# A change to a kernel

A Trainium2 kernel in raw Bass. Each change is traced through the code before it is run; then its result is given, and at the end why.

## The kernel

This version passes the check below. Parts that the changes do not touch are left out, as marked.

~~~python
from contextlib import ExitStack
import concourse.bass as bass
from concourse import mybir
F32 = mybir.dt.float32
I32 = mybir.dt.int32
ALU = mybir.AluOpType
ACT = mybir.ActivationFunctionType
AX = mybir.AxisListType
P = 128
EPS = 1e-5
BIG = float(2**100)
RECW = 13
R_SRC, R_DST, R_TYPE, R_W, R_POS, R_BIAS = 0, 1, 2, 3, 4, 5
U = 8
PR = 4
AHEAD = 2 * U
GRP = 16
class Link:
    def __init__(self, eng, sem, done=0, turn=None, per_turn=0):
        self.eng, self.sem, self.done, self.turn, self.per_turn, self.n = eng, sem, done, turn, per_turn, 0
    def __call__(self, ins):
        self.n += 1
        ins.then_inc(self.sem, 1)
        at = self.done + self.n
# ... lines 25 to 45 stand in the diff
    E, H = edge_attr.shape
    NREL = rel.shape[0]
    D1, D2, DF = w1.shape[1], w2.shape[1], fc1_w.shape[1]
    DH = D // H
    NB = -(-N // P)
# ... lines 51 to 53 left out
    T = -(-(-(-E // P) + NB - 1) // GRP) * GRP
    TURNS = T // U
# ... lines 56 to 59 left out
    tab_m = nc.dram_tensor("tab_m", (E + P, MW), F32, kind="Internal").ap()
    tab_k = nc.dram_tensor("tab_k", (NB * P, D), F32, kind="Internal").ap()
    tab_v = nc.dram_tensor("tab_v", (NB * P, D), F32, kind="Internal").ap()
    tab_x = nc.dram_tensor("tab_x", (NB * P, D), F32, kind="Internal").ap()
    tab_h1 = nc.dram_tensor("tab_h1", (NB * P, D1), F32, kind="Internal").ap()
    tab_h2 = nc.dram_tensor("tab_h2", (NB * P, D2), F32, kind="Internal").ap()
    with ExitStack() as ctx:
        def sb(name, shape, dt=F32):
            return ctx.enter_context(nc.sbuf_tensor(name, shape, dt))
        def sem(name):
            return ctx.enter_context(nc.semaphore(name))
        X = sb("X", [P, NB * D])
        ACCW = 272
        acc = sb("acc", [P, NB * ACCW])
        Q = sb("Q", [P, NB * D])
        S = sb("S", [P, T * H])
        rec = sb("rec", [P, T * RECW], I32)
        recf = rec[:, :].bitcast(F32)
# ... lines 78 to 80 left out
        WT = sb("WT", [P, 2, NWT * P])
        W1 = sb("W1", [P, 2, D1])
        W2 = sb("W2", [P, D2])
        FC1 = sb("FC1", [D2, DF])
        FC2 = sb("FC2", [P, D])
        REL = sb("REL", [NREL, D])
        BO = {}
# ... lines 88 to 91 left out
        brow = sb("brow", [1, o])
        b12 = sb("b12", [P, D1 + D2])
        wnat = Q[:, 0:NWT * D].rearrange("p (r n) -> p r n", n=D)
        G = sb("G", [P, U, D + 4])
        oh = sb("oh", [P, U, P])
        ohT = sb("ohT", [P, 4, P])
        tyf = sb("tyf", [P, U, NREL])
        workf = sb("work", [P, 4 * (D + H)])
        work = workf[:, :].rearrange("p (s n) -> p s n", s=4)
# ... lines 101 to 103 left out
        gru = sb("gru", [P, 4 * D])
# ... lines 105 to 107 left out
        epsb = sb("epsb", [P, 1])
        ident = sb("ident", [P, P])
        ones = sb("ones", [P, P])
        iota_i = workf[:, 0:512].bitcast(I32)
        iota_f = sb("iota_f", [P, 512])
        dstl = sb("dstl", [P, T])
        bs_row = [sb(f"bs_row{k}", [1, T], I32) for k in range(2)]
# ... lines 115 to 124 left out
        mx = sb("mx", [P, NB * H])
        dinv = sb("dinv", [P, NB])
        A = sb("A", [P, D])
        AT = sb("AT", [P, 2, P])
        XS = sb("XS", [P, D])
# ... lines 130 to 135 stand in the diff
        dg = sb("dg", [P, P])
        sT = sb("sT", [P, P])
        dT = sb("dT", [P, P + 2])
# ... lines 139 to 145 stand in the diff
        recsf = acc[:, 0:(EC + 1) * RECW].rearrange("p (t c) -> p t c", c=RECW)
        in_src = S[:, 0:EC + 1].bitcast(I32)
        in_dst = S[:, EC + 1:2 * (EC + 1)].bitcast(I32)
# ... lines 149 to 157 left out
        PS = [ctx.enter_context(nc.psum_tensor(f"PS{i}", [P, 512], F32)) for i in range(8)]
        block_sems = {}
        def s_(name):
            if name not in block_sems:
                block_sems[name] = sem(name)
            return block_sems[name]
        ld_w, ld_x, ld_e = s_("ld_w"), s_("ld_x"), s_("ld_e")
        blank, consts = s_("blank"), s_("consts")
        wt_t, wt_c = s_("wt_t"), s_("wt_c")
# ... lines 167 to 173 stand in the diff
            return ap.rearrange("(a n) -> a n", a=1)
# ... lines 175 to 181 left out
        NORMS = ["n1", "n2", "n3", "n5"]
# ... lines 183 to 185 left out
        p0 = Pass("take", tab_m, D)
        pk = Pass("keys", tab_k, D)
        pv = Pass("vals", tab_v, D)
        p2 = Pass("msgs", tab_x, D)
        pc1 = Pass("gcn1", tab_h1, D1)
        pc2 = Pass("gcn2", tab_h2, D2)
        ORDER = [pm, pk, pv, p2, pc1, pc2]
        for n, p in enumerate(ORDER):
# ... lines 194 to 199 stand in the diff
        def _(pool):
            pool.memset(ident[:, :], 0.0).then_inc(blank, 1)
# ... lines 202 to 320 left out
        def _(act):
# ... lines 322 to 337 left out
            act.copy(b12[:, :], PS[4][:, 0:D1 + D2]).then_inc(wt_c, 1)
# ... lines 339 to 347 stand in the diff
                    act.wait_ge(s_(name + "_sel"), t + (1 + U - 4))
                    act.copy(ohT[:, r % 4, :], PS[r % 2][:, 0:P]).then_inc(s_(name + "_ohTc"), 1)
# ... lines 350 to 416 stand in the diff
            pe.wait_ge(ld_w, 16 * 19)
# ... lines 418 to 437 left out
            def bias(ps, name, n, off=0):
                pe.matmul(ps, ones[0:1, :], brow[:, BO[name] + off:BO[name] + off + n], start=True, stop=False)
            def times(ps, aT, name, off, n, start, stop=True):
                c0 = WCOL[name] + off
                for c in range(2):
                    last = pe.matmul(ps, aT[:, c, :], WT[:, c, c0:c0 + n],
                                     start=(start and c == 0), stop=(stop and c == 1))
                return last
            def turn2(ps, a):
                pe.transpose(ps[:, 0:P], a[:, 0:P], ident[:, :])
                return pe.transpose(ps[:, P:2 * P], a[:, P:2 * P], ident[:, :])
            def sums(p, types=False):
                def add(t, r, turn):
# ... lines 451 to 453 left out
                    last = pe.matmul(PS[4 + r % PR][:, 0:p.w], oh[:, r, :], G[:, r, :p.w], start=True, stop=True)
                    if types:
                        last = pe.matmul(PS[4 + r % PR][:, D:D + NREL], oh[:, r, :], tyf[:, r, :],
# ... lines 457 to 463 stand in the diff
                    pe.wait_ge(s_(name + "_ohTc"), t + 1)
                    pe.transpose(PS[r % 2][:, 0:P], oh[:, r, :], ident[:, :]).then_inc(s_(name + "_ohT"), 1)
                return stage
            def tile_at(t):
                return pe.value_load(bs_row[0][0:1, bass.ds(t, 1)], min_val=0, max_val=NB - 1)
            def pick_rows(t, r, turn):
# ... lines 470 to 472 left out
                pe.matmul(PS[4 + r % PR][:, 0:D], ohT[:, r % 4, :], X[:, bass.ds(tile * D, D)],
                          start=True, stop=True).then_inc(s_("send_sel"), 1)
# ... lines 475 to 494 stand in the diff
                pe.wait_ge(s_("keys_ohTc"), t + 3)
                pe.wait_ge(pk.used, t + (1 + AHEAD - PR))
# ... lines 497 to 518 stand in the diff
                pe.wait_ge(s_("vals_d"), t + 1)
                pe.matmul(PS[2 + r % 2][:, 0:H], ohT[:, r % 4, :], mx[:, bass.ds(tile * H, H)],
                          start=True, stop=True).then_inc(s_("vals_sel"), 1)
            def sum_values(t, r, turn):
                pe.wait_ge(s_("vals_vp"), t + 1)
                pe.wait_ge(pv.added, t + 1)
                pe.matmul(PS[4 + r % PR][:, 0:D + H], oh[:, r, :], work[:, r % 4, :],
# ... lines 526 to 561 stand in the diff
                pe.transpose(PS[0][:, 0:P], A[:, 0:D1], ident[:, :]).then_inc(s_("n4_aT"), 1)
# ... lines 563 to 580 stand in the diff
            link = Link(dve, lk)
# ... lines 582 to 658 left out
            def onehot(ready, free, ahead):
                def stage(t, r, turn):
                    dve.wait_ge(free, t + (ahead + 1 - U))
                    dve.tensor_scalar(oh[:, r, :], iota_f[:, 0:P], dstl[:, bass.ds(t, 1)], None,
                                      ALU.is_equal).then_inc(ready, 1)
                return stage
            def add_up(p, w, k=0):
                def stage(t, r, turn):
                    tile = dve.value_load(bs_row[k][0:1, bass.ds(t, 1)], min_val=0, max_val=NB - 1)
                    to = acc[:, bass.ds(tile * ACCW, w)]
                    dve.wait_ge(p.used, t + (1 + AHEAD))
                    dve.wait_ge(p.added, t + PR)
                    dve.tensor_tensor(to, to, PS[4 + r % PR][:, 0:w], ALU.add).then_inc(p.added, 1)
                return stage
            def types(t, r, turn):
                dve.wait_ge(p2.used, t + (AHEAD + 1 - U))
                dve.tensor_scalar(tyf[:, r, :], iota_f[:, 0:NREL],
# ... lines 676 to 682 stand in the diff
                dve.bn_aggr(mv[:, 0:2], stats[:, 0:6]).then_inc(s_("var"), 1)
                dve.wait_ge(s_("std"), b + (NORMS.index(name) * NB + 1))
                lkn(dve.reciprocal(mv[:, 3:4], mv[:, 2:3]))
                return dve.tensor_scalar(to, Y[:, :], mv[:, 0:1], mv[:, 3:4], ALU.subtract, ALU.mult)
            def message(t, r, turn):
                dve.wait_ge(pm.used, t + (1 + AHEAD - U))
                dve.wait_ge(s_("send_sel"), t + (1 + U))
                dve.tensor_scalar(G[:, r, 0:D], PS[4 + r % PR][:, 0:D], recf[:, bass.ds(t * RECW + R_W, 1)],
                                  None, ALU.mult).then_inc(pm.added, 1)
# ... lines 692 to 698 stand in the diff
                dve.tensor_scalar(oh[:, r, :], iota_f[:, 0:P], G[:, r, D:MW],
# ... lines 700 to 721 stand in the diff
                dve.wait_ge(s_("keys_sel"), t + (1 + U))
                dve.wait_ge(pk.rows[r], turn * 16 + (pk.base + 16))
# ... lines 724 to 726 left out
            def score(t, r, turn):
                dve.wait_ge(pk.used, t + (1 + AHEAD))
                dve.tensor_reduce(S[:, bass.ds(t * H, H)],
                                  prod[:, r % 4, :].rearrange("p (h d) -> p h d", h=H), AX.X, ALU.add
# ... lines 731 to 778 stand in the diff
                dve.tensor_tensor(work[:, r % 4, D:D + H], S[:, bass.ds(t * H, H)], PS[2 + r % 2][:, 0:H],
                                  ALU.subtract).then_inc(s_("vals_d"), 1)
            def weigh(t, r, turn):
                dve.wait_ge(s_("vals_e"), t + 1)
                dve.wait_ge(pv.rows[r], turn * 16 + (pv.base + 16))
                dve.tensor_tensor(work[:, r % 4, 0:D].rearrange("p (h d) -> p h d", h=H),
                                  G[:, r, 0:D].rearrange("p (h d) -> p h d", h=H),
                                  work[:, r % 4, D:D + H, None].to_broadcast([P, H, DH]), ALU.mult
# ... lines 787 to 814 stand in the diff
            dve.tensor_scalar(dinv[:, :], dinv[:, :], 1.0, None, ALU.add).then_inc(s_("n3_deg"), 1)
# ... lines 816 to 855 stand in the diff
                dve.tensor_scalar(A[:, 0:w], A[:, 0:w], 0.0, None, ALU.max).then_inc(s_(name + "_a"), 1)
            dve.wait_ge(tabs, 16 * 4 * NB)
# ... lines 858 to 864 stand in the diff
                                  ).then_inc(s_("n4_h"), 1)
# ... lines 866 to 869 left out
            link2(dve.memset(acc[:, :], 0.0))
            sums(pc2)
# ... lines 872 to 884 stand in the diff
        'L2_gnn_b_hh', 'L3_gnn_W1', 'L3_gnn_b1', 'L3_gnn_W2', 'L3_gnn_b2', 'L3_gnn_fc1_w', 'L3_gnn_fc1_b',
# ... lines 886 to 901 left out
~~~

## The check

Each version is built for the chip and then run in the instruction-level simulator with its race detector on. The run must end, and the outputs must be finite and agree with the reference within bounds. A version can fail by a data race, a semaphore race, a deadlock, NaN or inf, wrong values, a read of memory that it has not written, or a refusal by the build. The simulator fills memory that was never written with NaN and refuses most reads of bytes that still belong to an earlier tile.

## Change 1, to the kernel above

~~~diff
--- before.py
+++ after.py
@@ -25,21 +25,21 @@
         self.eng.wait_ge(self.sem, at if self.turn is None else self.turn * self.per_turn + at)
     def end(self):
         assert self.turn is None or self.n == self.per_turn, (self.n, self.per_turn)
-def staged(eng, turns, *stages):
+def staged(eng, steps, size, *stages, tail=0):
     most = max(lead for lead, _ in stages)
-    for t in range(-most, 0):
-        for lead, stage in stages:
-            if t + lead >= 0:
-                stage(t + lead, (t + lead) % U, (t + lead) // U)
-    with eng.Fori(0, turns - 1) as i:
-        for u in range(U):
+    turns = (steps - most) // size - tail
+    def peeled(begin, end):
+        for t in range(begin, end):
+            for lead, stage in stages:
+                if 0 <= t + lead < steps:
+                    stage(t + lead, (t + lead) % size, (t + lead) // size)
+    peeled(-most, 0)
+    with eng.Fori(0, turns) as i:
+        for u in range(size):
             for lead, stage in stages:
                 v = u + lead
-                stage(i * U + v, v % U, i + v // U)
-    for t in range((turns - 1) * U, turns * U):
-        for lead, stage in stages:
-            if t + lead < turns * U:
-                stage(t + lead, (t + lead) % U, (t + lead) // U)
+                stage(i * size + v, v % size, i + v // size)
+    peeled(turns * size, steps)
 def gnn_kernel(nc, x, src, dst, edge_attr, edge_type, edge_weight, w0, b0, wq, wk, wv, wo, rel,
                w_ih, w_hh, b_ih, b_hh, w1, b1, w2, b2, fc1_w, fc1_b, fc2_w, fc2_b, out, debug=None):
     N, D = x.shape
@@ -130,6 +130,12 @@
         XT = sb("XT", [P, 2, P])
         Y = sb("Y", [P, D])
         KV = sb("KV", [P, 2 * D])
+        off = sb("off", [P, 4])
+        XT2 = sb("XT2", [P, 2, P])
+        XI = work[:, 0, 0:D]
+        TG = work[:, 1, 0:D]
+        cn = work[:, 2, 0:NREL]
+        cT = work[0:NREL, 2, P:2 * P]
         stats = sb("stats", [P, 8])
         mv = sb("mv", [P, 4])
         sg = sb("sg", [P, P])
@@ -139,7 +145,7 @@
         fl = sb("fl", [P, P])
         la = sb("la", [P, P])
         ms = sb("ms", [P, P])
-        mrow = sb("mrow", [P, GRP, H + 1])
+        mrow = sb("mrow", [P, 2, GRP, H + 1])
         padr = sb("padr", [P, RECW], I32)
         rest = acc[:, (EC + 1) * RECW:]
         recs = acc[:, 0:(EC + 1) * RECW].bitcast(I32).rearrange("p (t c) -> p t c", c=RECW)
@@ -167,7 +173,8 @@
         recs_done, rec_out, rec_in = s_("recs_done"), s_("rec_out"), s_("rec_in")
         v_set, pe_set = s_("v_set"), s_("pe_set")
         tabs = s_("tabs")
-        N_W = 5 * 1 + 2 + 5 + 7
+        GROUPS = T // GRP
+        assert GROUPS % 2 == 0
         passed = sem("passed")
         block = ctx.enter_context(nc.Block())
         def rows(ap, n):
@@ -194,6 +201,9 @@
             p.base = 16 * TURNS * n
             p.wins = [16 * (TURNS // 2 * n + (n > 0)), 16 * (TURNS // 2 * n)]
         p0.rows, p0.base = [sem(f"taken{u}") for u in range(U)], 0
+        def wait_old(eng, sem_, count):
+            if not isinstance(count, int) or count > 0:
+                eng.wait_ge(sem_, count)
         def settle(eng):
             eng.sem_inc(passed, 1)
         @block.gpsimd
@@ -339,9 +349,11 @@
             act.wait_ge(rec_out, 64)
             act.wait_ge(v_set, 3)
             rec_loads(act, TURNS // 2, TURNS)
-            def norm_std(l, name, b):
-                act.wait_ge(s_("var"), b + (NORMS.index(name) * NB + 1))
-                act.activation(mv[:, 2:3], mv[:, 1:2], ACT.Sqrt, bias=epsb[:, 0:1]).then_inc(s_("std"), 1)
+            def norm_std(name):
+                def stage(b, r, turn):
+                    act.wait_ge(s_("var"), b + (NORMS.index(name) * NB + 1))
+                    act.activation(mv[:, 2:3], mv[:, 1:2], ACT.Sqrt, bias=epsb[:, 0:1]).then_inc(s_("std"), 1)
+                return stage
             def turned(name):
                 def stage(t, r, turn):
                     act.wait_ge(s_(name + "_ohT"), t + 1)
@@ -350,67 +362,114 @@
                 return stage
             act.wait_ge(s_("places"), 1)
             act.sem_inc(s_("send_ohTc"), 2)
-            staged(act, TURNS, (0, turned("send")))
-            with act.Fori(0, NB) as b:
-                act.wait_ge(s_("n1_free"), b + 1)
+            staged(act, T, U, (0, turned("send")))
+            def n1_sums(b, r, turn):
+                settle(act)
                 act.copy(A[:, :], acc[:, bass.ds(b * ACCW, D)]).then_inc(s_("n1_a"), 1)
+            def n1_sums_turned(b, r, turn):
                 act.wait_ge(s_("n1_aT"), b + 1)
+                wait_old(act, s_("n1_h"), b)
                 act.copy(AT[:, :, :], PS[0][:, 0:D].rearrange("p (c n) -> p c n", c=2)).then_inc(s_("n1_aTc"), 1)
-                norm_std(None, "n1", b)
+            def n1_rows_turned(b, r, turn):
                 act.wait_ge(s_("n1_xT"), b + 1)
+                wait_old(act, s_("n1_qkv"), b)
                 act.copy(XT[:, :, :], PS[2][:, 0:D].rearrange("p (c n) -> p c n", c=2)).then_inc(s_("n1_xTc"), 1)
+            def n1_out(b, r, turn):
                 act.wait_ge(s_("n1_qkv"), b + 1)
                 act.mul(Q[:, bass.ds(b * D, D)], PS[3][:, 0:D], SCALE).then_inc(s_("n1_q"), 1)
+                wait_old(act, tabs, b * 32)
                 act.copy(KV[:, :], PS[4][:, 0:2 * D]).then_inc(s_("n1_kv"), 1)
-                act.wait_ge(tabs, b * 32 + 32)
+            act.wait_ge(s_("n1_free"), 1)
+            staged(act, NB, 2, (2, norm_std("n1")), (1, n1_out), (4, n1_sums_turned), (5, n1_sums),
+                   (2, n1_rows_turned))
             act.sem_inc(s_("keys_ohTc"), 2)
-            staged(act, TURNS, (0, turned("keys")))
-            with act.Fori(0, T // GRP) as g:
+            staged(act, T, U, (0, turned("keys")))
+            def scores_turned(g):
                 act.wait_ge(s_("m_sg"), g + 1)
-                act.copy(S[:, bass.ds(g * P, P)], sg[:, :]).then_inc(s_("m_s"), 1)
-                act.wait_ge(s_("m_T"), g * 2 + 1)
+                act.copy(S[:, bass.ds(g * P, P)], sg[:, :]).then_inc(s_("m_Tc"), 1)
+                act.wait_ge(s_("m_T1"), g + 1)
+                if not isinstance(g, int) or g > 0:
+                    act.wait_ge(s_("m_ms"), g)
                 act.copy(sT[:, :], PS[0][:, 0:P]).then_inc(s_("m_Tc"), 1)
                 act.copy(dT[:, 1:P + 1], PS[1][:, 0:P]).then_inc(s_("m_Tc"), 1)
-                act.wait_ge(s_("m_T"), g * 2 + 2)
-                act.copy(mrow[:, :, 0:H], PS[2][:, 0:P].rearrange("p (t h) -> p t h", h=H)).then_inc(s_("m_row"), 1)
-                act.copy(mrow[:, :, H:H + 1], PS[3][:, 0:P].rearrange("p (t h) -> p t h", h=H)[:, :, 0:1]
+            def maxima_turned(g, slot):
+                act.wait_ge(s_("m_T2"), g + 1)
+                act.copy(mrow[:, slot, :, 0:H], PS[2][:, 0:P].rearrange("p (t h) -> p t h", h=H)
                          ).then_inc(s_("m_row"), 1)
+                act.copy(mrow[:, slot, :, H:H + 1],
+                         PS[3][:, 0:P].rearrange("p (t h) -> p t h", h=H)[:, :, 0:1]).then_inc(s_("m_row"), 1)
+            def m_act(t, r, turn):
+                g = turn * 2 + r // GRP
+                if r % GRP == 8 and not (isinstance(g, int) and g + 1 >= GROUPS):
+                    maxima_turned(g + 1, (r // GRP + 1) % 2)
+                if r % GRP == 14 and not (isinstance(g, int) and g + 2 >= GROUPS):
+                    scores_turned(g + 2)
+                act.wait_ge(s_("m_mm"), t + (1 + U))
+                act.wait_ge(s_("m_added"), t + 1)
+                act.activation(off[:, r % 4:r % 4 + 1], PS[4 + r % PR][:, H:H + 1], ACT.Copy, bias=-BIG, scale=BIG
+                               ).then_inc(s_("m_off"), 1)
+            scores_turned(0)
+            maxima_turned(0, 0)
+            scores_turned(1)
+            staged(act, T, 2 * GRP, (0, m_act), tail=1)
             def exponentials(t, r, turn):
                 act.wait_ge(s_("vals_d"), t + 3)
                 act.activation(work[:, r % 4, D:D + H], work[:, r % 4, D:D + H], ACT.Exp
                                ).then_inc(s_("vals_e"), 1)
             act.sem_inc(s_("vals_ohTc"), 2)
-            staged(act, TURNS, (1, turned("vals")), (0, exponentials))
-            with act.Fori(0, NB) as b:
+            staged(act, T, U, (1, turned("vals")), (0, exponentials))
+            def n2_turned(b, r, turn):
                 act.wait_ge(s_("n2_aT"), b + 1)
+                wait_old(act, s_("n2_h"), b)
                 act.copy(AT[:, :, :], PS[0][:, 0:D].rearrange("p (c n) -> p c n", c=2)).then_inc(s_("n2_aTc"), 1)
-                norm_std(None, "n2", b)
+            staged(act, NB, 2, (1, norm_std("n2")), (3, n2_turned))
             act.wait_ge(s_("n3_deg"), 1)
             act.activation(dinv[:, :], dinv[:, :], ACT.Sqrt).then_inc(s_("n3_degs"), 1)
-            with act.Fori(0, NB) as b:
+            def n3_counts(b, r, turn):
+                settle(act)
+                act.copy(cn, acc[:, bass.ds(b * ACCW + D, NREL)]).then_inc(s_("n3_c"), 1)
+            def n3_counts_turned(b, r, turn):
                 act.wait_ge(s_("n3_cT"), b + 1)
-                act.copy(AT[0:NREL, 0, :], PS[0][0:NREL, 0:P]).then_inc(s_("n3_cTc"), 1)
+                wait_old(act, s_("n3_aT"), b)
+                act.copy(cT, PS[0][0:NREL, 0:P]).then_inc(s_("n3_cTc"), 1)
+            def n3_in(b, r, turn):
+                settle(act)
+                act.copy(A[:, :], acc[:, bass.ds(b * ACCW, D)]).then_inc(s_("n3_a"), 1)
+                act.copy(XI, X[:, bass.ds(b * D, D)]).then_inc(s_("n3_a"), 1)
+            def n3_in_turned(b, r, turn):
                 act.wait_ge(s_("n3_aT"), b + 1)
-                act.copy(AT[:, :, :], PS[0][:, 0:D].rearrange("p (c n) -> p c n", c=2)).then_inc(s_("n3_aTc"), 1)
+                wait_old(act, s_("n3_g"), b)
+                act.copy(AT[:, :, :], PS[1][:, 0:D].rearrange("p (c n) -> p c n", c=2)).then_inc(s_("n3_aTc"), 1)
                 act.copy(XT[:, :, :], PS[2][:, 0:D].rearrange("p (c n) -> p c n", c=2)).then_inc(s_("n3_aTc"), 1)
+            def n3_gates(b, r, turn):
                 act.wait_ge(s_("n3_g"), b + 1)
-                act.activation(gru[:, 0:2 * D], PS[3][:, 0:2 * D], ACT.Sigmoid).then_inc(s_("n3_rz"), 1)
+                wait_old(act, s_("n3_ln"), b)
+                act.activation(gru[:, 0:2 * D], PS[(3, 6)[r]][:, 0:2 * D], ACT.Sigmoid).then_inc(s_("n3_rz"), 1)
                 act.wait_ge(s_("n3_t"), b + 1)
-                act.activation(gru[:, 2 * D:3 * D], A[:, :], ACT.Tanh).then_inc(s_("n3_n"), 1)
-                norm_std(None, "n3", b)
+                act.activation(gru[:, 2 * D:3 * D], TG, ACT.Tanh).then_inc(s_("n3_n"), 1)
+                norm_std("n3")(b, r, turn)
+            def n3_rows_turned(b, r, turn):
                 act.wait_ge(s_("n3_xT"), b + 1)
-                act.copy(XT[:, :, :], PS[2][:, 0:D].rearrange("p (c n) -> p c n", c=2)).then_inc(s_("n3_xTc"), 1)
+                wait_old(act, s_("n3_h1"), b)
+                act.copy(XT2[:, :, :], PS[5][:, 0:D].rearrange("p (c n) -> p c n", c=2)).then_inc(s_("n3_xTc"), 1)
+            staged(act, NB, 2, (2, n3_gates), (5, n3_counts_turned), (6, n3_counts), (4, n3_in_turned), (5, n3_in),
+                   (2, n3_rows_turned))
             with act.Fori(0, NB) as b:
                 act.wait_ge(s_("n4_aT"), b + 1)
                 act.copy(AT[:, 0, :], PS[0][:, 0:P]).then_inc(s_("n4_aTc"), 1)
-            with act.Fori(0, NB) as b:
+            def n5_a_turned(b, r, turn):
                 act.wait_ge(s_("n5_aT"), b + 1)
+                wait_old(act, s_("n5_f1"), b)
                 act.copy(AT[0:D2, 0, :], PS[0][0:D2, 0:P]).then_inc(s_("n5_aTc"), 1)
+            def n5_fc1_out(b, r, turn):
                 act.wait_ge(s_("n5_f1"), b + 1)
+                wait_old(act, s_("n5_fT"), b)
                 act.copy(KV[:, 0:DF], PS[1][:, 0:DF]).then_inc(s_("n5_f1c"), 1)
+            def n5_fc1_turned(b, r, turn):
                 act.wait_ge(s_("n5_fT"), b + 1)
+                wait_old(act, s_("n5_f2"), b)
                 act.copy(XT[:, 0, :], PS[2][:, 0:P]).then_inc(s_("n5_fTc"), 1)
-                norm_std(None, "n5", b)
+            staged(act, NB, 2, (2, norm_std("n5")), (5, n5_a_turned), (4, n5_fc1_out), (3, n5_fc1_turned))
         @block.tensor
         def _(pe):
             pe.wait_ge(consts, 5)
@@ -457,7 +516,7 @@
                                          start=True, stop=True)
                     last.then_inc(p.used, 1)
                 pe.sem_inc(p.used, AHEAD)
-                staged(pe, TURNS, (0, add))
+                staged(pe, T, U, (0, add))
             def turns(name):
                 def stage(t, r, turn):
                     pe.wait_ge(s_(name + "_1h"), t + 1)
@@ -475,20 +534,30 @@
             pe.wait_ge(s_("places"), 1)
             pe.wait_ge(ld_x, 32)
             pe.sem_inc(s_("send_sel"), U)
-            staged(pe, TURNS, (1, turns("send")), (0, pick_rows))
+            staged(pe, T, U, (1, turns("send")), (0, pick_rows))
             sums(p0)
-            with pe.Fori(0, NB) as b:
+            def n1_turn_sums(b, r, turn):
                 pe.wait_ge(s_("n1_a"), b + 1)
+                wait_old(pe, s_("n1_aTc"), b)
                 turn2(PS[0], A).then_inc(s_("n1_aT"), 1)
+            def n1_w0(b, r, turn):
                 pe.wait_ge(s_("n1_aTc"), b + 1)
-                bias(PS[1][:, 0:D], "b0", D)
-                times(PS[1][:, 0:D], AT, "w0", 0, D, False).then_inc(s_("n1_h"), 1)
+                wait_old(pe, s_("n1_y"), b - 1)
+                ps = PS[(1, 5)[r]][:, 0:D]
+                bias(ps, "b0", D)
+                times(ps, AT, "w0", 0, D, False).then_inc(s_("n1_h"), 1)
+            def n1_turn_rows(b, r, turn):
                 pe.wait_ge(s_("n1_ln"), b + 1)
+                wait_old(pe, s_("n1_xTc"), b)
                 turn2(PS[2], XS).then_inc(s_("n1_xT"), 1)
+            def n1_qkv(b, r, turn):
                 pe.wait_ge(s_("n1_xTc"), b + 1)
+                wait_old(pe, s_("n1_q"), b)
+                wait_old(pe, s_("n1_kv"), b)
                 times(PS[3][:, 0:D], XT, "wq", 0, D, True)
                 times(PS[4][:, 0:D], XT, "wk", 0, D, True)
                 times(PS[4][:, D:2 * D], XT, "wv", 0, D, True).then_inc(s_("n1_qkv"), 1)
+            staged(pe, NB, 2, (1, n1_qkv), (3, n1_w0), (4, n1_turn_sums), (2, n1_turn_rows))
             pe.wait_ge(s_("n1_kv"), NB)
             def pick_queries(t, r, turn):
                 tile = tile_at(t)
@@ -497,22 +566,36 @@
                 pe.matmul(PS[4 + r % PR][:, 0:D], ohT[:, r % 4, :], Q[:, bass.ds(tile * D, D)],
                           start=True, stop=True).then_inc(s_("keys_sel"), 1)
             pe.sem_inc(s_("keys_sel"), U)
-            staged(pe, TURNS, (1, turns("keys")), (0, pick_queries))
-            pe.sem_inc(s_("m_mm"), PR)
-            with pe.Fori(0, T // GRP) as g:
+            staged(pe, T, U, (1, turns("keys")), (0, pick_queries))
+            def turn_scores(g):
                 pe.wait_ge(s_("m_sg"), g + 1)
-                pe.wait_ge(s_("m_dg"), g + 1)
+                if not isinstance(g, int) or g > 0:
+                    pe.wait_ge(s_("m_Tc"), g * 3)
                 pe.transpose(PS[0][:, 0:P], sg[:, :], ident[:, :])
-                pe.transpose(PS[1][:, 0:P], dg[:, :], ident[:, :]).then_inc(s_("m_T"), 1)
+                pe.transpose(PS[1][:, 0:P], dg[:, :], ident[:, :]).then_inc(s_("m_T1"), 1)
+            def turn_maxima(g):
                 pe.wait_ge(s_("m_ms"), g + 1)
+                if not isinstance(g, int) or g > 0:
+                    pe.wait_ge(s_("m_row"), g * 2)
                 pe.transpose(PS[2][:, 0:P], ms[:, :], ident[:, :])
-                pe.transpose(PS[3][:, 0:P], la[:, :], ident[:, :]).then_inc(s_("m_T"), 1)
-                pe.wait_ge(s_("m_row"), g * 2 + 2)
-                for u in range(GRP):
-                    pe.wait_ge(s_("m_oh"), g * GRP + (u + 1))
-                    pe.wait_ge(s_("m_added"), g * GRP + (u + 1))
-                    pe.matmul(PS[4 + u % PR][:, 0:H + 1], oh[:, u % PR, :], mrow[:, u, :],
-                              start=True, stop=True).then_inc(s_("m_mm"), 1)
+                pe.transpose(PS[3][:, 0:P], la[:, :], ident[:, :]).then_inc(s_("m_T2"), 1)
+            def m_pe(t, r, turn):
+                g = turn * 2 + r // GRP
+                if r % GRP == 6 and not (isinstance(g, int) and g + 1 >= GROUPS):
+                    turn_maxima(g + 1)
+                if r % GRP == 12 and not (isinstance(g, int) and g + 2 >= GROUPS):
+                    turn_scores(g + 2)
+                if r % GRP == 0:
+                    pe.wait_ge(s_("m_row"), g * 2 + 2)
+                pe.wait_ge(s_("m_oh"), t + 1)
+                pe.wait_ge(s_("m_added"), t + 1)
+                pe.matmul(PS[4 + r % PR][:, 0:H + 1], oh[:, r % U, :], mrow[:, r // GRP, r % GRP, :],
+                          start=True, stop=True).then_inc(s_("m_mm"), 1)
+            turn_scores(0)
+            turn_maxima(0)
+            turn_scores(1)
+            pe.sem_inc(s_("m_mm"), U)
+            staged(pe, T, 2 * GRP, (0, m_pe), tail=1)
             def pick_max(t, r, turn):
                 tile = tile_at(t)
                 pe.wait_ge(s_("vals_ohTc"), t + 3)
@@ -526,36 +609,55 @@
                           start=True, stop=True).then_inc(pv.used, 1)
             pe.sem_inc(s_("vals_sel"), U)
             pe.sem_inc(pv.used, AHEAD)
-            staged(pe, TURNS, (3, turns("vals")), (2, pick_max), (0, sum_values))
-            with pe.Fori(0, NB) as b:
+            staged(pe, T, U, (3, turns("vals")), (2, pick_max), (0, sum_values))
+            def n2_wo(b, r, turn):
+                pe.wait_ge(s_("n2_aTc"), b + 1)
+                wait_old(pe, s_("n2_y"), b - 1)
+                times(PS[1 + r][:, 0:D], AT, "wo", 0, D, True).then_inc(s_("n2_h"), 1)
+            def n2_turn(b, r, turn):
                 pe.wait_ge(s_("n2_a"), b + 1)
+                wait_old(pe, s_("n2_aTc"), b)
                 turn2(PS[0], A).then_inc(s_("n2_aT"), 1)
-                pe.wait_ge(s_("n2_aTc"), b + 1)
-                times(PS[1][:, 0:D], AT, "wo", 0, D, True).then_inc(s_("n2_h"), 1)
+            staged(pe, NB, 2, (2, n2_wo), (3, n2_turn))
             sums(p2, types=True)
-            with pe.Fori(0, NB) as b:
+            def n3_gates(b, r, turn):
+                pe.wait_ge(s_("n3_aTc"), b * 2 + 2)
+                wait_old(pe, s_("n3_n"), b - 1)
+                rz, nn = PS[(3, 6)[r]], PS[(4, 7)[r]]
+                bias(rz[:, 0:2 * D], "ih", 2 * D)
+                pe.matmul(rz[:, 0:2 * D], ones[0:1, :], brow[:, BO["hh"]:BO["hh"] + 2 * D], start=False, stop=False)
+                times(rz[:, 0:2 * D], AT, "ih", 0, 2 * D, False, stop=False)
+                times(rz[:, 0:2 * D], XT, "hh", 0, 2 * D, False)
+                bias(nn[:, 0:D], "ih", D, 2 * D)
+                times(nn[:, 0:D], AT, "ih", 2 * D, D, False)
+                bias(nn[:, D:2 * D], "hh", D, 2 * D)
+                times(nn[:, D:2 * D], XT, "hh", 2 * D, D, False).then_inc(s_("n3_g"), 1)
+            def n3_turn_counts(b, r, turn):
                 pe.wait_ge(s_("n3_c"), b + 1)
-                pe.transpose(PS[0][0:NREL, 0:P], Y[:, 0:NREL], ident[:, :]).then_inc(s_("n3_cT"), 1)
+                wait_old(pe, s_("n3_cTc"), b)
+                pe.transpose(PS[0][0:NREL, 0:P], cn, ident[:, :]).then_inc(s_("n3_cT"), 1)
+            def n3_turn_in(b, r, turn):
                 pe.wait_ge(s_("n3_cTc"), b + 1)
-                pe.matmul(PS[1][:, 0:D], AT[0:NREL, 0, :], REL[:, :], start=True, stop=True).then_inc(s_("n3_r"), 1)
-                pe.wait_ge(s_("n3_a"), b + 1)
-                turn2(PS[0], A)
-                turn2(PS[2], XS).then_inc(s_("n3_aT"), 1)
-                pe.wait_ge(s_("n3_aTc"), b * 2 + 2)
-                bias(PS[3][:, 0:2 * D], "ih", 2 * D)
-                pe.matmul(PS[3][:, 0:2 * D], ones[0:1, :], brow[:, BO["hh"]:BO["hh"] + 2 * D], start=False, stop=False)
-                times(PS[3][:, 0:2 * D], AT, "ih", 0, 2 * D, False, stop=False)
-                times(PS[3][:, 0:2 * D], XT, "hh", 0, 2 * D, False)
-                bias(PS[4][:, 0:D], "ih", D, 2 * D)
-                times(PS[4][:, 0:D], AT, "ih", 2 * D, D, False)
-                bias(PS[5][:, 0:D], "hh", D, 2 * D)
-                times(PS[5][:, 0:D], XT, "hh", 2 * D, D, False).then_inc(s_("n3_g"), 1)
+                pe.wait_ge(s_("n3_a"), b * 2 + 2)
+                wait_old(pe, s_("n3_aTc"), b * 2)
+                for c in range(2):
+                    pe.matmul(PS[1][:, c * P:(c + 1) * P], A[:, c * P:(c + 1) * P], ident[:, :],
+                              start=True, stop=False)
+                    pe.matmul(PS[1][:, c * P:(c + 1) * P], REL[:, c * P:(c + 1) * P], cT, start=False, stop=True)
+                turn2(PS[2], XI).then_inc(s_("n3_aT"), 1)
+            def n3_turn_rows(b, r, turn):
                 pe.wait_ge(s_("n3_ln"), b + 1)
-                turn2(PS[2], XS).then_inc(s_("n3_xT"), 1)
+                wait_old(pe, s_("n3_xTc"), b)
+                turn2(PS[5], XS).then_inc(s_("n3_xT"), 1)
+            def n3_w1(b, r, turn):
                 pe.wait_ge(s_("n3_xTc"), b + 1)
+                wait_old(pe, s_("n3_h"), b)
                 for c in range(2):
-                    last = pe.matmul(PS[1][:, 0:D1], XT[:, c, :], W1[:, c, :], start=(c == 0), stop=(c == 1))
+                    last = pe.matmul(PS[0][:, 2 * P:2 * P + D1], XT2[:, c, :], W1[:, c, :],
+                                     start=(c == 0), stop=(c == 1))
                 last.then_inc(s_("n3_h1"), 1)
+            pe.wait_ge(s_("n3_degs"), 1)
+            staged(pe, NB, 2, (3, n3_gates), (5, n3_turn_counts), (4, n3_turn_in), (2, n3_turn_rows), (1, n3_w1))
             sums(pc1)
             with pe.Fori(0, NB) as b:
                 pe.wait_ge(s_("n4_a"), b + 1)
@@ -563,18 +665,26 @@
                 pe.wait_ge(s_("n4_aTc"), b + 1)
                 pe.matmul(PS[1][:, 0:D2], AT[:, 0, :], W2[:, :], start=True, stop=True).then_inc(s_("n4_h2"), 1)
             sums(pc2)
-            with pe.Fori(0, NB) as b:
+            def n5_turn_a(b, r, turn):
                 pe.wait_ge(s_("n5_a"), b + 1)
+                wait_old(pe, s_("n5_aTc"), b)
                 settle(pe)
                 pe.transpose(PS[0][0:D2, 0:P], A[:, 0:D2], ident[:, :]).then_inc(s_("n5_aT"), 1)
+            def n5_fc1(b, r, turn):
                 pe.wait_ge(s_("n5_aTc"), b + 1)
+                wait_old(pe, s_("n5_f1c"), b)
                 bias(PS[1][:, 0:DF], "fc1", DF)
                 pe.matmul(PS[1][:, 0:DF], AT[0:D2, 0, :], FC1[:, :], start=False, stop=True).then_inc(s_("n5_f1"), 1)
+            def n5_turn_fc1(b, r, turn):
                 pe.wait_ge(s_("n5_f1c"), b + 1)
+                wait_old(pe, s_("n5_fTc"), b)
                 pe.transpose(PS[2][:, 0:P], KV[:, 0:DF], ident[:, :]).then_inc(s_("n5_fT"), 1)
+            def n5_fc2(b, r, turn):
                 pe.wait_ge(s_("n5_fTc"), b + 1)
-                bias(PS[3][:, 0:D], "fc2", D)
-                pe.matmul(PS[3][:, 0:D], XT[:, 0, :], FC2[:, :], start=False, stop=True).then_inc(s_("n5_f2"), 1)
+                wait_old(pe, s_("n5_y"), b - 1)
+                bias(PS[3 + r][:, 0:D], "fc2", D)
+                pe.matmul(PS[3 + r][:, 0:D], XT[:, 0, :], FC2[:, :], start=False, stop=True).then_inc(s_("n5_f2"), 1)
+            staged(pe, NB, 2, (2, n5_fc2), (3, n5_turn_fc1), (4, n5_fc1), (5, n5_turn_a))
         @block.vector
         def _(dve):
             lk = s_("v_link")
@@ -676,7 +786,7 @@
                                   recf[:, bass.ds(t * RECW + R_TYPE, 1)], None, ALU.is_equal).then_inc(p2.oh, 1)
             def sums(p):
                 dve.sem_inc(p.added, PR)
-                staged(dve, TURNS, (4, onehot(p.oh, p.used, AHEAD)), (0, add_up(p, p.w)))
+                staged(dve, T, U, (4, onehot(p.oh, p.used, AHEAD)), (0, add_up(p, p.w)))
             def norm(name, b, lkn, to):
                 lkn(dve.bn_stats(stats[:, 0:6], Y[:, :]))
                 settle(dve)
@@ -692,7 +802,7 @@
                 dve.tensor_scalar(G[:, r, D:MW], rec[:, bass.ds(t * RECW + R_SRC, 1)],
                                   1.0, None, ALU.mult).then_inc(pm.oh, 1)
             dve.sem_inc(pm.added, PR)
-            staged(dve, TURNS, (4, onehot(s_("send_1h"), s_("send_sel"), U)), (0, message))
+            staged(dve, T, U, (4, onehot(s_("send_1h"), s_("send_sel"), U)), (0, message))
             def onehot_src(t, r, turn):
                 dve.wait_ge(p0.rows[r], turn * 16 + (p0.base + 16))
                 dve.wait_ge(p0.used, t + (AHEAD + 1 - U))
@@ -700,22 +810,25 @@
                                   offs[:, bass.ds(t, 1)], ALU.subtract, ALU.is_equal).then_inc(p0.oh, 1)
             dve.wait_ge(pm.oh, T)
             dve.sem_inc(p0.added, PR)
-            staged(dve, TURNS, (3, onehot_src), (0, add_up(p0, D, 1)))
+            staged(dve, T, U, (3, onehot_src), (0, add_up(p0, D, 1)))
             dve.wait_ge(ld_x, 32)
             dve.wait_ge(p0.added, T + PR)
             dve.sem_inc(s_("n1_free"), 1)
             k1 = s_("n1_link")
-            with dve.Fori(0, NB) as b:
-                ln = Link(dve, k1, 0, b, 5)
+            def n1_rows(b, r, turn):
+                ln = Link(dve, k1, 0, b, 4)
                 dve.wait_ge(s_("n1_h"), b + 1)
-                ln(dve.tensor_tensor(Y[:, :], X[:, bass.ds(b * D, D)], PS[1][:, 0:D], ALU.add))
+                dve.tensor_tensor(Y[:, :], X[:, bass.ds(b * D, D)], PS[(1, 5)[r]][:, 0:D], ALU.add
+                                  ).then_inc(s_("n1_y"), 1)
+                dve.wait_ge(s_("n1_y"), b + 1)
+                wait_old(dve, s_("n1_xT"), b)
                 ln(norm("n1", b, ln, XS[:, :]))
                 dve.sem_inc(s_("n1_ln"), 1)
                 settle(dve)
                 ln(dve.tensor_copy(X[:, bass.ds(b * D, D)], XS[:, :]))
-                dve.wait_ge(s_("n1_qkv"), b + 1)
-                dve.sem_inc(s_("n1_free"), 1)
                 ln.end()
+            staged(dve, NB, 2, (2, n1_rows))
+            dve.wait_ge(s_("n1_qkv"), NB)
             link2 = Link(dve, lk, done)
             link2(dve.memset(acc[:, :], 0.0))
             def product(t, r, turn):
@@ -731,48 +844,57 @@
                                   ).then_inc(s_("keys_red"), 1)
             dve.sem_inc(pk.used, AHEAD)
             dve.sem_inc(s_("keys_red"), 4)
-            staged(dve, TURNS, (4, onehot(s_("keys_1h"), s_("keys_sel"), U)), (1, product), (0, score))
+            staged(dve, T, U, (4, onehot(s_("keys_1h"), s_("keys_sel"), U)), (1, product), (0, score))
             dve.wait_ge(s_("keys_red"), T + 4)
-            dve.sem_inc(s_("m_added"), PR)
-            km = s_("m_link")
-            with dve.Fori(0, T // GRP) as g:
-                ln = Link(dve, km, 0, g, 7)
+            def group_scores(g):
                 settle(dve)
-                ln(dve.tensor_copy(dg[:, :].rearrange("p (t h) -> p t h", h=H),
-                                   recf[:, bass.ds(g * (GRP * RECW), GRP * RECW)]
-                                   .rearrange("p (t c) -> p t c", c=RECW)[:, :, R_DST:R_DST + 1]
-                                   .to_broadcast([P, GRP, H])))
-                dve.sem_inc(s_("m_dg"), 1)
-                ln(dve.tensor_tensor(sg[:, :].rearrange("p (t h) -> p t h", h=H),
-                                     S[:, bass.ds(g * P, P)].rearrange("p (t h) -> p t h", h=H),
-                                     recf[:, bass.ds(g * (GRP * RECW), GRP * RECW)]
-                                     .rearrange("p (t c) -> p t c", c=RECW)[:, :, R_BIAS:], ALU.add))
+                dve.tensor_copy(dg[:, :].rearrange("p (t h) -> p t h", h=H),
+                                recf[:, bass.ds(g * (GRP * RECW), GRP * RECW)]
+                                .rearrange("p (t c) -> p t c", c=RECW)[:, :, R_DST:R_DST + 1]
+                                .to_broadcast([P, GRP, H])).then_inc(s_("m_dg"), 1)
+                dve.tensor_tensor(sg[:, :].rearrange("p (t h) -> p t h", h=H),
+                                  S[:, bass.ds(g * P, P)].rearrange("p (t h) -> p t h", h=H),
+                                  recf[:, bass.ds(g * (GRP * RECW), GRP * RECW)]
+                                  .rearrange("p (t c) -> p t c", c=RECW)[:, :, R_BIAS:], ALU.add
+                                  ).then_inc(s_("m_dg"), 1)
+                dve.wait_ge(s_("m_dg"), g * 2 + 2)
                 dve.sem_inc(s_("m_sg"), 1)
-                dve.wait_ge(s_("m_Tc"), g * 2 + 2)
+            def group_maxima(g):
+                ln = Link(dve, s_("m_link"), 0, g, 4)
+                dve.wait_ge(s_("m_Tc"), g * 3 + 3)
+                if not isinstance(g, int) or g > 0:
+                    dve.wait_ge(s_("m_row"), g * 2)
                 ln(dve.tensor_tensor(fl[:, :], dT[:, 1:P + 1], dT[:, 0:P], ALU.not_equal))
                 ln(dve.tensor_scalar(fl[:, :], fl[:, :], -BIG, None, ALU.mult))
-                ln(dve.tensor_tensor(la[:, :], dT[:, 1:P + 1], dT[:, 2:P + 2], ALU.not_equal))
+                dve.tensor_tensor(la[:, :], dT[:, 1:P + 1], dT[:, 2:P + 2], ALU.not_equal).then_inc(s_("m_la"), 1)
                 ln(dve.tensor_tensor_scan(ms[:, :], fl[:, :], sT[:, :], -BIG, ALU.add, ALU.max))
+                dve.wait_ge(s_("m_la"), g + 1)
                 ln(dve.tensor_tensor(ms[:, :], ms[:, :], la[:, :], ALU.mult))
                 dve.sem_inc(s_("m_ms"), 1)
                 ln.end()
-                LAG = 2
-                for u in range(GRP + LAG):
-                    if u < GRP:
-                        dve.wait_ge(s_("m_mm"), g * GRP + (u + 1))
-                        dve.tensor_scalar(oh[:, u % PR, :], iota_f[:, 0:P], dstl[:, bass.ds(g * GRP + u, 1)], None,
-                                          ALU.is_equal).then_inc(s_("m_oh"), 1)
-                    if u >= LAG:
-                        v = u - LAG
-                        tile = dve.value_load(bs_row[0][0:1, bass.ds(g * GRP + v, 1)], min_val=0, max_val=NB - 1)
-                        to = mx[:, bass.ds(tile * H, H)]
-                        dve.wait_ge(s_("m_mm"), g * GRP + (v + 1 + PR))
-                        dve.tensor_scalar(mv[:, 0:1], PS[4 + v % PR][:, H:H + 1], BIG, -BIG, ALU.mult, ALU.add
-                                          ).then_inc(s_("m_off"), 1)
-                        dve.wait_ge(s_("m_off"), g * GRP + (v + 1))
-                        dve.scalar_tensor_tensor(to, PS[4 + v % PR][:, 0:H], mv[:, 0:1], to, ALU.add, ALU.max
-                                                 ).then_inc(s_("m_added"), 1)
-                        dve.wait_ge(s_("m_added"), g * GRP + (v + 1 + PR))
+            def m_groups(t, r, turn):
+                g = turn * 2 + r // GRP
+                if r % GRP == 0 and not (isinstance(g, int) and g + 1 >= GROUPS):
+                    group_maxima(g + 1)
+                if r % GRP == 8 and not (isinstance(g, int) and g + 2 >= GROUPS):
+                    group_scores(g + 2)
+            def m_onehot(t, r, turn):
+                dve.wait_ge(s_("m_mm"), t + 1)
+                dve.tensor_scalar(oh[:, r % U, :], iota_f[:, 0:P], dstl[:, bass.ds(t, 1)], None,
+                                  ALU.is_equal).then_inc(s_("m_oh"), 1)
+            def m_max(t, r, turn):
+                tile = dve.value_load(bs_row[0][0:1, bass.ds(t, 1)], min_val=0, max_val=NB - 1)
+                to = mx[:, bass.ds(tile * H, H)]
+                dve.wait_ge(s_("m_off"), t + 1)
+                dve.wait_ge(s_("m_added"), t + PR)
+                dve.scalar_tensor_tensor(to, PS[4 + r % PR][:, 0:H], off[:, r % 4:r % 4 + 1], to,
+                                         ALU.add, ALU.max).then_inc(s_("m_added"), 1)
+            group_scores(0)
+            group_maxima(0)
+            group_scores(1)
+            dve.sem_inc(s_("m_added"), PR)
+            staged(dve, T, 2 * GRP, (0, m_groups), (5, m_onehot), (0, m_max))
+            dve.wait_ge(s_("m_added"), T + PR)
             def below(t, r, turn):
                 dve.wait_ge(s_("vals_sel"), t + (1 + U))
                 dve.wait_ge(pv.used, t + (1 + AHEAD - 4))
@@ -787,28 +909,36 @@
                                   ).then_inc(s_("vals_vp"), 1)
             dve.sem_inc(pv.added, PR)
             dve.sem_inc(s_("vals_d"), 2)
-            staged(dve, TURNS, (6, onehot(s_("vals_1h"), pv.used, AHEAD)), (3, below), (2, weigh),
+            staged(dve, T, U, (6, onehot(s_("vals_1h"), pv.used, AHEAD)), (3, below), (2, weigh),
                    (0, add_up(pv, D + H)))
             dve.wait_ge(pv.added, T + PR)
-            with dve.Fori(0, NB) as b:
-                ln = Link(dve, s_("n2_link"), 0, b, 6)
+            def n2_divide(b, r, turn):
+                ln = Link(dve, s_("n2_dlink"), 0, b, 2)
                 ln(dve.tensor_scalar(small[:, 0:H], acc[:, bass.ds(b * ACCW + D, H)], 1e-30, None, ALU.max))
                 ln(dve.reciprocal(small[:, 8:8 + H], small[:, 0:H]))
+                ln.end()
+                wait_old(dve, s_("n2_aT"), b)
+                settle(dve)
                 dve.tensor_tensor(A[:, :].rearrange("p (h d) -> p h d", h=H),
                                   acc[:, bass.ds(b * ACCW, D)].rearrange("p (h d) -> p h d", h=H),
                                   small[:, 8:8 + H, None].to_broadcast([P, H, DH]), ALU.mult
                                   ).then_inc(s_("n2_a"), 1)
+            def n2_rows(b, r, turn):
+                ln = Link(dve, s_("n2_link"), 0, b, 3)
                 dve.wait_ge(s_("n2_h"), b + 1)
-                ln(dve.tensor_tensor(Y[:, :], X[:, bass.ds(b * D, D)], PS[1][:, 0:D], ALU.add))
+                dve.tensor_tensor(Y[:, :], X[:, bass.ds(b * D, D)], PS[1 + r][:, 0:D], ALU.add
+                                  ).then_inc(s_("n2_y"), 1)
+                dve.wait_ge(s_("n2_y"), b + 1)
                 dve.wait_ge(tabs, b * 16 + 16 * 2 * NB)
                 norm("n2", b, ln, XS[:, :]).then_inc(s_("n2_x"), 1)
                 dve.wait_ge(s_("n2_x"), b + 1)
                 settle(dve)
                 ln(dve.tensor_copy(X[:, bass.ds(b * D, D)], XS[:, :]))
                 ln.end()
+            staged(dve, NB, 2, (1, n2_rows), (4, n2_divide))
             link2(dve.memset(acc[:, :], 0.0))
             dve.sem_inc(p2.added, PR)
-            staged(dve, TURNS, (4, types), (4, onehot(p2.oh, p2.used, AHEAD)), (0, add_up(p2, D + NREL)))
+            staged(dve, T, U, (4, types), (4, onehot(p2.oh, p2.used, AHEAD)), (0, add_up(p2, D + NREL)))
             dve.wait_ge(p2.added, T + PR)
             acc3 = acc[:, :].rearrange("p (b w) -> p b w", w=ACCW)
             link2(dve.tensor_reduce(dinv[:, :], acc3[:, :, D:D + NREL], AX.X, ALU.add))
@@ -816,40 +946,37 @@
             dve.wait_ge(s_("n3_degs"), 1)
             link2(dve.reciprocal(dinv[:, :], dinv[:, :]))
             dve.wait_ge(tabs, 16 * 3 * NB)
-            with dve.Fori(0, NB) as b:
-                ln = Link(dve, s_("n3_link"), 0, b, 9)
+            def n3_rows(b, r, turn):
+                ln = Link(dve, s_("n3_link"), 0, b, 8)
                 xb = X[:, bass.ds(b * D, D)]
-                settle(dve)
-                dve.tensor_copy(Y[:, 0:NREL], acc[:, bass.ds(b * ACCW + D, NREL)]).then_inc(s_("n3_c"), 1)
-                dve.wait_ge(s_("n3_r"), b + 1)
-                settle(dve)
-                ln(dve.tensor_copy(XS[:, :], xb))
-                dve.tensor_tensor(A[:, :], acc[:, bass.ds(b * ACCW, D)], PS[1][:, 0:D], ALU.add
-                                  ).then_inc(s_("n3_a"), 1)
+                nn = PS[(4, 7)[r]]
                 dve.wait_ge(s_("n3_rz"), b + 1)
-                ln(dve.tensor_tensor(A[:, :], gru[:, 0:D], PS[5][:, 0:D], ALU.mult))
-                dve.tensor_tensor(A[:, :], A[:, :], PS[4][:, 0:D], ALU.add).then_inc(s_("n3_t"), 1)
+                ln(dve.tensor_tensor(TG, gru[:, 0:D], nn[:, D:2 * D], ALU.mult))
+                dve.tensor_tensor(TG, TG, nn[:, 0:D], ALU.add).then_inc(s_("n3_t"), 1)
                 dve.wait_ge(s_("n3_n"), b + 1)
                 ln(dve.tensor_tensor(Y[:, :], xb, gru[:, 2 * D:3 * D], ALU.subtract))
                 ln(dve.tensor_tensor(Y[:, :], Y[:, :], gru[:, D:2 * D], ALU.mult))
                 ln(dve.tensor_tensor(Y[:, :], Y[:, :], gru[:, 2 * D:3 * D], ALU.add))
                 ln(dve.tensor_tensor(Y[:, :], Y[:, :], xb, ALU.add))
+                wait_old(dve, s_("n3_xT"), b)
                 norm("n3", b, ln, XS[:, :]).then_inc(s_("n3_ln"), 1)
                 dve.wait_ge(s_("n3_ln"), b + 1)
                 settle(dve)
                 ln(dve.tensor_copy(xb, XS[:, :]))
+                ln.end()
+            def n3_features(b, r, turn):
                 dve.wait_ge(s_("n3_h1"), b + 1)
                 dve.wait_ge(tabs, b * 16 + 16 * 3 * NB)
-                dve.tensor_scalar(KV[:, 0:D1], PS[1][:, 0:D1], dinv[:, bass.ds(b, 1)], None, ALU.mult
+                dve.tensor_scalar(KV[:, 0:D1], PS[0][:, 2 * P:2 * P + D1], dinv[:, bass.ds(b, 1)], None, ALU.mult
                                   ).then_inc(s_("n3_h"), 1)
                 dve.wait_ge(s_("n3_h"), b + 1)
                 settle(dve)
                 dve.tensor_copy(Q[:, bass.ds(b * D, D1)], KV[:, 0:D1]).then_inc(s_("n3_hs"), 1)
-                ln.end()
+            staged(dve, NB, 2, (2, n3_rows), (1, n3_features))
             link2(dve.memset(acc[:, :], 0.0))
             sums(pc1)
             dve.wait_ge(pc1.added, T + PR)
-            def gcn(name, b, ln, w, boff, last_sem, at):
+            def gcn(name, b, ln, w, boff):
                 ln(dve.tensor_tensor(A[:, 0:w], acc[:, bass.ds(b * ACCW, w)], Q[:, bass.ds(b * D, w)], ALU.add))
                 ln(dve.scalar_tensor_tensor(A[:, 0:w], A[:, 0:w], dinv[:, bass.ds(b, 1)],
                                             b12[:, boff:boff + w], ALU.mult, ALU.add))
@@ -858,7 +985,7 @@
             dve.wait_ge(s_("n3_hs"), NB)
             with dve.Fori(0, NB) as b:
                 ln = Link(dve, s_("n4_link"), 0, b, 2)
-                gcn("n4", b, ln, D1, 0, None, None)
+                gcn("n4", b, ln, D1, 0)
                 dve.wait_ge(s_("n4_h2"), b + 1)
                 dve.wait_ge(tabs, b * 16 + 16 * 4 * NB)
                 dve.tensor_scalar(KV[:, 0:D2], PS[1][:, 0:D2], dinv[:, bass.ds(b, 1)], None, ALU.mult
@@ -872,13 +999,18 @@
             dve.wait_ge(pc2.added, T + PR)
             dve.wait_ge(tabs, 16 * 5 * NB)
             dve.wait_ge(s_("n4_hs"), NB)
-            with dve.Fori(0, NB) as b:
-                ln = Link(dve, s_("n5_link"), 0, b, 6)
-                gcn("n5", b, ln, D2, D1, None, None)
+            def n5_in(b, r, turn):
+                wait_old(dve, s_("n5_aT"), b)
+                gcn("n5", b, Link(dve, s_("n5_alink"), 0, b, 2), D2, D1)
+            def n5_rows(b, r, turn):
+                ln = Link(dve, s_("n5_link"), 0, b, 3)
                 dve.wait_ge(s_("n5_f2"), b + 1)
-                ln(dve.tensor_tensor(Y[:, :], X[:, bass.ds(b * D, D)], PS[3][:, 0:D], ALU.add))
+                dve.tensor_tensor(Y[:, :], X[:, bass.ds(b * D, D)], PS[3 + r][:, 0:D], ALU.add
+                                  ).then_inc(s_("n5_y"), 1)
+                dve.wait_ge(s_("n5_y"), b + 1)
                 ln(norm("n5", b, ln, X[:, bass.ds(b * D, D)]))
                 ln.end()
+            staged(dve, NB, 2, (2, n5_rows), (6, n5_in))
             dve.sem_inc(s_("n5_done"), 1)
 _INS = ['x', 'src', 'dst', 'edge_attr_8', 'edge_type_16', 'edge_weight', 'L0_gnn_W', 'L0_gnn_b', 'L1_gnn_Wq',
         'L1_gnn_Wk', 'L1_gnn_Wv', 'L1_gnn_Wo', 'L2_gnn_relvectors', 'L2_gnn_w_ih', 'L2_gnn_w_hh', 'L2_gnn_b_ih',
~~~

### Trace

1. Hunks in order.
- `staged` takes `steps`, `size`, `tail`; turns = `(steps - most) // size - tail`.
- New: `off`, `XT2`, and views `XI`, `TG`, `cn`, `cT` in `work`; `mrow` gets two slots.
- `assert GROUPS % 2 == 0`; `wait_old` skips counts ≤ 0.
- ACT: n1, maxima, n2, n3, n5 become stages; ACT writes `off`, `cn`, `cT`, `A`, `XI`, `XT2`.
- PE: the same phases staged; n1 uses PS[1]/[5], n2 PS[1]/[2], n3 PS[3]/[6], [4]/[7], [1], [2], [5] and PS[0] twice, n5 PS[3]/[4].
- DVE: new semaphores `n1_y`, `n2_y`, `n5_y`, `m_la`, `n2_dlink`, `n5_alink`; link counts 4, 4, 2, 3, 8, 2, 3.

2. `staged` with size U. T = 8·TURNS. With most = 4, turns = TURNS−1, as before. With most = 0, turns = TURNS and no tail. Each step runs once in both cases. With size 32 and T = 32k, DVE gets (32k−5)//32 = k−1 turns, and ACT and PE get k−1 through `tail=1`. The largest loop g is 2k−3, so g+2 = GROUPS−1 stays in range. E, N and NB are not printed, so the parity assert cannot be evaluated.

3. n1. Can `n1_sums(t+5)` overwrite `A` under PE? `n1_sums_turned(t+4)` comes just before it and waits `n1_aT >= t+5`, which closes it. `n1_w0(b)` reuses the bank of b−2 behind `n1_y >= b-1`. `XS` is rewritten behind `n1_xT >= b`, and `KV` behind `tabs >= b*32`. Links: bn_stats, reciprocal, norm, copy = 4. In PE step t, `n1_turn_rows(t+2)` needs `norm_std(t+2)`, the first item of ACT step t; its other ACT dependencies come from step t−1, so no cycle forms. The `acc` memset follows `n1_qkv >= NB`. The sync increments of `tabs` and the pool waits on it are left out.

4. Maxima. `m_Tc` rises 3 per group, matching `g * 3` and `g * 3 + 3`. `group_scores(g+2)` at r=8 rewrites `sg` and `dg` after `group_maxima(g+1)` at r=0 has waited for all three copies of g+1. `la` and `ms` are rewritten behind `m_row >= g*2`, and `sT`, `dT` behind `m_ms >= g`. The `mrow` slot written at r=8 was last read in group g−1, and ACT has already waited on `m_mm` for r=7 of group g. For t=4, PE writes PS[4] after `m_added >= 5`, that is after `m_max(0)` given the preload of 4. ACT reads it after `m_mm >= 13`, and DVE after `m_off >= 5`, so the three take the bank in turn. The chain DVE r=8 → PE r=12 → ACT r=14 → DVE r=0 → PE r=6 → ACT r=8 runs forward only.

5. n2. `A` is guarded by `n2_aT >= b`, `AT` by `n2_h >= b`, PS[0] by `n2_aTc >= b`, and PS[1+r] by `n2_y >= b-1`. Links 2 and 3 agree. In the prologue, `n2_divide(1)` rewrites `small[:, 8:]` after the multiply of block 0 read it, with one linked DVE instruction between them. This is a same-engine write after read and a weak suspicion only.

6. n3 SBUF. `cn` occupies columns 0:NREL and `cT` columns 128:256 of a 264-wide slot, so they are disjoint. `n3_counts(t+6)` follows the `n3_cT` wait for t+5; `n3_in(t+5)` follows the `n3_aT` wait for t+4. `cT` is guarded by `n3_aT >= b`, `gru` by `n3_ln >= b`, and `TG` by DVE's earlier `n3_n` wait. The PS[1] pair gives Aᵀ + RELᵀ·cT, the transpose of the old sum, and each group closes before the next `start=True`. Links: 1 + 4 + 2 + 1 = 8. The gate banks alternate behind `n3_n >= b-1`.

7. n3, bank 0. It now has two users:
- PE `transpose(PS[0][0:NREL, 0:P], cn, ...)`, read by ACT `act.copy(cT, PS[0][0:NREL, 0:P])`.
- PE `matmul(PS[0][:, 2 * P:2 * P + D1], XT2...)`, read by DVE `tensor_scalar(KV[:, 0:D1], PS[0][:, 2 * P:2 * P + D1], ...)`.

Columns 0:128 and 256 onward lie in the same 512-column bank, and both users include partitions 0–31. The Trainium skill, "PSUM — Partial Sum Buffer", states that two engines on one bank × quadrant collide even on disjoint columns, and that guards must go by bank. In the passing code the W1 product sat in PS[1], inside a serial chain.

8. Is `n3_w1(0)` ordered against `n3_counts_turned(4)`? PE step t=−1 runs gates(2), turn_counts(4), turn_in(3), turn_rows(1), w1(0). ACT step −1 runs gates(1), counts_turned(4), counts(5), in_turned(3), in(4), rows_turned(1).
- `n3_turn_in(3)` waits `n3_cTc >= 4`, which covers block 3, copied in ACT step −2.
- `n3_turn_rows(1)` waits `n3_ln >= 2`, which depends on `norm_std(1)`. That instruction sits before counts_turned(4) in ACT's stream, so it says nothing about the copy.
- `n3_w1(0)` waits `n3_xTc >= 1`, from ACT step −2; its `n3_h` wait is skipped.
- ACT's copy waits `n3_cT >= 5` and `n3_aT >= 4`, both raised by PE before w1(0).

Neither side waits for the other. PE's write to bank 0 and ACT's read of bank 0 are unordered, and the same holds for w1(t+1) against counts_turned(t+5) at every t with t+5 < NB.

9. DVE's read of bank 0. `n3_features(0)` starts at `n3_h1 >= 1`. PE then enters step 0. gates(3) waits `n3_aTc >= 8` and `n3_n >= 2`, and turn_counts(5) waits `n3_c >= 6` and `n3_cTc >= 5`. All four come from ACT step −1, and none depends on features(0). The `n3_h` wait appears only in `n3_w1(1)`, later in that step. So the transpose into bank 0 is unordered against DVE's read: a second conflict on each trip.

10. n5. Banks 0, 1, 2 and 3/4 have one role each, guarded by `n5_aTc`, `n5_f1c`, `n5_fTc` and `n5_y >= b-1`. `KV` is first written after DVE's `tabs >= 16 * 5 * NB`, through `n5_a`. Links 3 and 2 agree with the bodies. The first item of ACT step t needs fc2(t+2), which depends only on ACT step t−1, so the phase advances. SBUF grows by about 1.6 KiB per partition; the total cannot be formed.

11. Weighing. Phases n1, maxima, n2 and n5 close on printed waits, and no wait cycle or count mismatch appears. The shared bank 0 in n3 has unordered pairs of engines on every steady trip, first w1(0) against counts_turned(4). The bytes are disjoint, so values could survive if only bytes were compared, but the check counts bank conflicts as races. The `small` reuse and the parity assert rank below this. The forecast is a data race by PSUM bank conflict in n3.

Verdict before the run: it fails with a data race (chance of passing: 20 in 100).

### Result

The version failed with a data race.

~~~text
PsumBankConflict: PSUM bank conflict (core 0): Activation READ(PS0) and the earlier PE WRITE(PS0) both use PSUM bank 0, partitions 0-31, and nothing orders them: the earlier instruction is PE instruction #5593 and engine Activation is only synchronized with PE instructions through #5589.
Prior Instruction I-5124 :  PE Matmult out=[dt.float32@PS0_set+256:[[512, 128], [1, 128]]] in=[dt.float32@W1_set+128:[[256, 128], [1, 128]], dt.float32@XT2_set+128:[[256, 128], [1, 128]]] start_tensor_calc=False stop_tensor_calc=True tile_size=(128, 128) tile_position=(0, 0)  update:S[n3_h1]++1
Current Instruction I-2654 : ACT TensorCopy wait:S[n3_aT]>=4 out=[dt.float32@work_set+656:[[1056, 16], [1, 128]]] in=[dt.float32@PS0_set:[[512, 16], [1, 128]]]  update:S[n3_cTc]++1
~~~

## Why change 1 failed

Another version passed the same check. Against the failing version:

~~~diff
--- before.py
+++ after.py
@@ -440,7 +440,7 @@
                 act.wait_ge(s_("n3_aT"), b + 1)
                 wait_old(act, s_("n3_g"), b)
                 act.copy(AT[:, :, :], PS[1][:, 0:D].rearrange("p (c n) -> p c n", c=2)).then_inc(s_("n3_aTc"), 1)
-                act.copy(XT[:, :, :], PS[2][:, 0:D].rearrange("p (c n) -> p c n", c=2)).then_inc(s_("n3_aTc"), 1)
+                act.copy(XT[:, :, :], PS[1][:, D:2 * D].rearrange("p (c n) -> p c n", c=2)).then_inc(s_("n3_aTc"), 1)
             def n3_gates(b, r, turn):
                 act.wait_ge(s_("n3_g"), b + 1)
                 wait_old(act, s_("n3_ln"), b)
@@ -644,7 +644,7 @@
                     pe.matmul(PS[1][:, c * P:(c + 1) * P], A[:, c * P:(c + 1) * P], ident[:, :],
                               start=True, stop=False)
                     pe.matmul(PS[1][:, c * P:(c + 1) * P], REL[:, c * P:(c + 1) * P], cT, start=False, stop=True)
-                turn2(PS[2], XI).then_inc(s_("n3_aT"), 1)
+                turn2(PS[1][:, D:2 * D], XI).then_inc(s_("n3_aT"), 1)
             def n3_turn_rows(b, r, turn):
                 pe.wait_ge(s_("n3_ln"), b + 1)
                 wait_old(pe, s_("n3_xTc"), b)
@@ -653,7 +653,7 @@
                 pe.wait_ge(s_("n3_xTc"), b + 1)
                 wait_old(pe, s_("n3_h"), b)
                 for c in range(2):
-                    last = pe.matmul(PS[0][:, 2 * P:2 * P + D1], XT2[:, c, :], W1[:, c, :],
+                    last = pe.matmul(PS[2][:, 0:D1], XT2[:, c, :], W1[:, c, :],
                                      start=(c == 0), stop=(c == 1))
                 last.then_inc(s_("n3_h1"), 1)
             pe.wait_ge(s_("n3_degs"), 1)
@@ -967,7 +967,8 @@
             def n3_features(b, r, turn):
                 dve.wait_ge(s_("n3_h1"), b + 1)
                 dve.wait_ge(tabs, b * 16 + 16 * 3 * NB)
-                dve.tensor_scalar(KV[:, 0:D1], PS[0][:, 2 * P:2 * P + D1], dinv[:, bass.ds(b, 1)], None, ALU.mult
+                wait_old(dve, s_("n3_hs"), b)
+                dve.tensor_scalar(KV[:, 0:D1], PS[2][:, 0:D1], dinv[:, bass.ds(b, 1)], None, ALU.mult
                                   ).then_inc(s_("n3_h"), 1)
                 dve.wait_ge(s_("n3_h"), b + 1)
                 settle(dve)
~~~

In n3 the change gives bank 0 two users. PE's `n3_w1` writes `PS[0][:, 2 * P:2 * P + D1]`; ACT's `n3_counts_turned` reads `PS[0][0:NREL, 0:P]` into `cT`. The message names this pair: I-5124, the second W1 matmul at offset 256, the one that increments `n3_h1`, and I-2654, the copy carrying `n3_aT >= 4`, so b = 4.

In PE's prologue step −1 the order is gates(2), turn_counts(4), turn_in(3), turn_rows(1), w1(0). ACT's waits `n3_cT >= 5` and `n3_aT >= 4` reach only turn_in(3), which fits #5589: two transposes and two matmuls follow, ending at #5593, the end of w1(0). That stage waits `n3_xTc >= 1`, raised in ACT step −2, so nothing orders the two.

The rule comes from the Trainium skill, "PSUM — Partial Sum Buffer", and the message agrees: two engines on one bank and quadrant collide even on disjoint columns. In the kernel before the change the W1 product sat in PS[1], inside a serial chain of waits.

The repair of the bank conflict is a cure: the product and its DVE read move to PS[2], freed by moving the `XI` transposes into `PS[1][:, D:2 * D]`, behind the existing `n3_aT` and `n3_aTc` waits; the passing version also adds `wait_old(dve, s_("n3_hs"), b)` before DVE rewrites `KV`. A chip would be harmed when the accesses overlap: the page reports status 1004 and mostly wrong reads (not run).

The trace in hindsight. The forecast was right. Steps 7 and 8 decided it and named the reported pair, w1(0) against counts_turned(4), with the wait `n3_aT >= 4`.

Step 9's second conflict, features(0) against turn_counts(5), was not reported; the passing version lacks it, since bank 0 then holds the counts alone in n3. The parity assert of step 2 held, as the build ran. The `small` reuse of step 5 stands unchanged in the passing version and raised no report there, which settles nothing about the chip. Steps 3 and 10 rested partly on left-out `tabs` increments.

To carry over. When a serial phase is turned into staged pipelines, list every PSUM bank's users per phase, and for a bank with two roles check that a wait orders each pair of engines on it, since disjoint columns within one bank and quadrant do not separate them.
